# A change to a kernel

A Trainium2 kernel in Tile for eight cores. Each change is traced through the code before it is run; then its result is given, and at the end why.

## The inputs

From the reference program:

~~~python
kernel_name = 'mk_conv_seq_d2_conv_nchw256_258f44'
~~~

The reference program's inputs, by name, type and shape, before any split over the cores:

~~~text
x: bfloat16 [4, 256, 64, 64]
L0_conv_theta_w: bfloat16 [128, 256]
L0_conv_theta_b: bfloat16 [128]
L0_conv_phi_w: bfloat16 [128, 256]
L0_conv_phi_b: bfloat16 [128]
L0_conv_g_w: bfloat16 [128, 256]
L0_conv_g_b: bfloat16 [128]
L0_conv_w_w: bfloat16 [256, 128]
L0_conv_w_b: bfloat16 [256]
L0_conv_gamma: bfloat16 [256]
L0_conv_beta: bfloat16 [256]
L1_conv_theta_w: bfloat16 [32, 256]
L1_conv_theta_b: bfloat16 [32]
L1_conv_phi_w: bfloat16 [32, 256]
L1_conv_phi_b: bfloat16 [32]
L1_conv_g_w: bfloat16 [128, 256]
L1_conv_g_b: bfloat16 [128]
L1_conv_out_w: bfloat16 [256, 128]
L1_conv_out_b: bfloat16 [256]
L1_conv_gamma: bfloat16 [1]
~~~

## The kernel

This version passes the check below.

~~~python
from concourse import mybir
import concourse.bass as bass
from concourse.libnrt import logical_to_physical_core_id, PhysicalAddress, get_dma_mask_from_physical
AF = mybir.ActivationFunctionType
ALU = mybir.AluOpType
AX = mybir.AxisListType
BF = mybir.dt.bfloat16
F32 = mybir.dt.float32
NCH = 8
CW = 256
HALF = 2048.0
FULL = 4096.0
SHIFT = 45.0
def input_shard_spec():
    return {"x": (("core_a", "core_b"), None, "hbm", None)}
def _route(arm, dst_rank):
    r = arm.logical % 8
    base = arm.logical - r
    node = base + dst_rank
    dst = PhysicalAddress.from_phys(logical_to_physical_core_id(node % 128, node // 128, trn_type="TRN2"))
    mask = get_dma_mask_from_physical(arm.pa.phys, dst.phys)
    return dst, mask
def kernel(tc, ins, outs):
    nc = tc.nc
    with tc.sbuf_pool(name="sb", bufs=1) as pool, tc.psum_pool(name="ps", bufs=1) as pp:
        with tc.manual_schedule():
            _body(tc, nc, ins, outs, pool, pp)
def _body(tc, nc, ins, outs, pool, pp):
    out = outs[0]
    def T(shape, dt, name):
        return pool.tile(shape, dt, name=name)
    turn = {}
    def P(tag, shape, dt=F32):
        base, n, step = {"E": (0, 4, 1), "S": (0, 2, 2), "C": (4, 2, 1), "D": (6, 2, 1), "X": (0, 4, 1)}[tag]
        i = turn.get(tag, 0)
        turn[tag] = i + 1
        off = (base + (i % n) * step) * 2048
        return pp.tile(shape, dt, offset=off, bufs=1, name="ps_" + tag)
    def B(bank, shape, dt=F32):
        return pp.tile(shape, dt, offset=bank * 2048, bufs=1, name=f"ps_{bank}")
    V, A, G_, PE, SP = nc.vector, nc.scalar, nc.gpsimd, nc.tensor, nc.sync
    xx = T([128, 2, 2048], BF, "xx")
    xin = ins["x"][0].rearrange("(k p) a b -> p k (a b)", p=128)
    A.dma_start(out=xx[:, :, 256:512], in_=xin[:, :, 256:512])
    for lo, hi in ((0, 256), (512, 1024), (1024, 1536), (1536, 2048)):
        SP.dma_start(out=xx[:, :, lo:hi], in_=xin[:, :, lo:hi])
    wnat = T([128, 3, 256], BF, "wnat")
    for i, nm in enumerate(["phi", "g", "theta"]):
        SP.dma_start(out=wnat[:, i, :], in_=ins[f"L0_conv_{nm}_w"][:, :])
    wonat = T([128, 2, 128], BF, "wonat")
    SP.dma_start(out=wonat[:], in_=ins["L0_conv_w_w"].rearrange("(h p) i -> p h i", p=128))
    rowb = T([1, 2, 128], BF, "rowb")
    SP.dma_start(out=rowb[:, 0, :], in_=ins["L0_conv_phi_b"].rearrange("(o c) -> o c", o=1))
    SP.dma_start(out=rowb[:, 1, :], in_=ins["L0_conv_g_b"].rearrange("(o c) -> o c", o=1))
    g1nat = T([128, 256], BF, "g1nat")
    SP.dma_start(out=g1nat[:], in_=ins["L1_conv_g_w"][:, :])
    ownat = T([128, 2, 128], BF, "ownat")
    SP.dma_start(out=ownat[:], in_=ins["L1_conv_out_w"].rearrange("(h p) i -> p h i", p=128))
    pid = SP.partition_id()
    A.preload_act_table_set("natural_log_exp_and_others")
    ident = T([128, 128], BF, "ident")
    idf = T([128, 128], BF, "idf")
    V.memset(idf[:], 0.0)
    G_.affine_select(out=ident[:], in_=idf[:], compare_op=ALU.not_equal, fill=1.0, base=0,
                     pattern=[[-1, 128]], channel_multiplier=1)
    epsc = T([128, 1], F32, "epsc")
    V.memset(epsc[:], 1e-5)
    rowf = T([1, 2, 128], F32, "rowf")
    V.memset(rowf[:], 0.0)
    shf = T([128, 1], F32, "shf")
    V.memset(shf[:], -SHIFT)
    XT = T([128, 16, 257], BF, "XT")
    V.memset(XT[:, :, 256:257], 1.0)
    ones = T([128, 1], F32, "ones")
    V.memset(ones[:], 1.0)
    w1nat = T([96, 2, 256], BF, "w1nat")
    G_.memset(w1nat[:], 0.0)
    colb = T([128, 9], BF, "colb")
    tb1 = T([128, 1], BF, "tb1")
    G_.memset(tb1[:], 0.0)
    for i, nm in enumerate(["theta", "phi"]):
        for e in range(2):
            G_.dma_start(out=w1nat[64 * e:64 * e + 32, i, :], in_=ins[f"L1_conv_{nm}_w"][:, :])
    G_.dma_start(out=colb[:, 0:1], in_=ins["L0_conv_theta_b"].rearrange("(c o) -> c o", o=1))
    G_.dma_start(out=colb[:, 1:3], in_=ins["L0_conv_gamma"].rearrange("(h c) -> c h", h=2), allow_slow_non_contiguous=True)
    G_.dma_start(out=colb[:, 8:9], in_=ins["L1_conv_gamma"].rearrange("(o c) -> o c", o=1).broadcast_to([128, 1]))
    G_.dma_start(out=colb[:, 3:5], in_=ins["L0_conv_beta"].rearrange("(h c) -> c h", h=2), allow_slow_non_contiguous=True)
    G_.dma_start(out=colb[:, 5:6], in_=ins["L1_conv_g_b"].rearrange("(c o) -> c o", o=1))
    G_.dma_start(out=colb[:, 6:8], in_=ins["L1_conv_out_b"].rearrange("(h c) -> c h", h=2), allow_slow_non_contiguous=True)
    G_.dma_start(out=tb1[0:32, :], in_=ins["L1_conv_theta_b"].rearrange("(c o) -> c o", o=1))
    G_.dma_start(out=tb1[64:96, :], in_=ins["L1_conv_theta_b"].rearrange("(c o) -> c o", o=1))
    colf = T([128, 9], F32, "colf")
    tb1f = T([128, 1], F32, "tb1f")
    gT = T([128, 4, 132], BF, "gT")
    NM = T([128, 2, 97], BF, "NM")
    gamf = colf[:, 8:9]
    G_.tensor_scalar(rowf[:, 0, :], rowb[:, 0, :], HALF, None, ALU.mult)
    G_.memset(gT[:, :, 128:132], 1.0)
    G_.tensor_copy(colf[:], colb[:])
    G_.tensor_copy(tb1f[:], tb1[:])
    kt_rx = T([128, 128], BF, "kt_rx")
    st_rx = T([128, 8, 4], F32, "st_rx")
    phi_rx = T([96, 512], BF, "phi_rx")
    g_rx = T([128, 4, 132], BF, "g_rx")
    ok_rx = T([128, 8, 1], F32, "ok_rx")
    orx = [T([128, 8, 2, CW], BF, f"orx{k}") for k in range(NCH)]
    orx2 = [T([128, 8, 2, CW], BF, f"orx2_{k}") for k in range(NCH)]
    shared = [kt_rx, st_rx, phi_rx, g_rx, ok_rx] + orx + orx2
    with tc.collective(replica_groups=[list(range(8))], shared_outs=[s[:] for s in shared], sems=15 + NCH) as cc:
        def pair_send(dst_ap, src_ap, sem):
            for arm in tc.SwitchCoreId([mybir.EngineType.Pool], n=256):
                dst, mask = _route(arm, (arm.logical % 8) ^ 1)
                cc.remote_dma(dst_ap, src_ap, remote_sem=cc.sems[sem], pid=dst.pnc, routing_id=dst.rid,
                              dma_engine_mask=mask)
                cc.wait_inc(cc.sems[sem], bin(mask).count("1"), acquire=[dst_ap])
        def ctile(shape, dt=F32):
            return P("C", shape, dt)
        def dtile(shape, dt=F32):
            return P("D", shape, dt)
        def stile(shape, dt=F32):
            return P("S", shape, dt)
        def etile(shape, dt=F32):
            return P("E", shape, dt)
        wu = dtile([128, 128], BF)
        for _ in range(16):
            PE.transpose(wu[:], ident[:], ident[:])
        WT = T([128, 2, 384], BF, "WT")
        WoT = T([128, 256], BF, "WoT")
        outT = T([128, 256], BF, "outT")
        W1T = T([128, 2, 320], BF, "W1T")
        GG = []
        def xpose(q):
            ta = P("X", [128, 3, 256], BF)
            tb = P("X", [128, 1, 256], BF)
            for i in range(4):
                for k in range(2):
                    nt = q * 4 + i
                    dst = ta[:, i, k * 128:(k + 1) * 128] if i < 3 else tb[:, 0, k * 128:(k + 1) * 128]
                    PE.transpose(dst, xx[:, k, nt * 128:(nt + 1) * 128], ident[:])
            V.tensor_copy(XT[:, q * 4:q * 4 + 3, 0:256], ta[:])
            A.activation(out=XT[:, q * 4 + 3:q * 4 + 4, 0:256], in_=tb[:], func=AF.Copy)
        def gram(q):
            if q == 0:
                GG.append(ctile([128, 512]))
                GG.append(ctile([128, 512]))
            for i in range(4):
                nt = q * 4 + i
                PE.matmul(GG[0][:, 0:257], lhsT=XT[:, nt, 0:128], rhs=XT[:, nt, :], start=(nt == 0), stop=(nt == 15))
                PE.matmul(GG[1][:, 0:129], lhsT=XT[:, nt, 128:256], rhs=XT[:, nt, 128:257], start=(nt == 0), stop=(nt == 15))
        xpose(0)
        xpose(1)
        gram(0)
        xpose(2)
        gram(1)
        xpose(3)
        for k in range(2):
            wp = dtile([128, 3, 128], BF)
            for i in range(3):
                PE.transpose(wp[:, i, :], wnat[:, i, k * 128:(k + 1) * 128], ident[:])
            A.activation(out=WT[:, k, :], in_=wp[:].rearrange("p a b -> p (a b)"), func=AF.Copy)
        gram(2)
        wp = dtile([128, 2, 128], BF)
        for h in range(2):
            PE.transpose(wp[:, h, :], wonat[:, h, :], ident[:])
        A.activation(out=WoT[:], in_=wp[:].rearrange("p a b -> p (a b)"), func=AF.Copy)
        gram(3)
        G = T([128, 257], BF, "G")
        Gb = T([128, 257], BF, "Gb")
        G10 = T([128, 128], BF, "G10")
        A.activation(out=Gb[:, 128:257], in_=GG[1][:, 0:129], func=AF.Copy)
        V.tensor_copy(G[:], GG[0][:, 0:257])
        th0 = T([128, 2048], BF, "th0")
        thps = {}
        def theta0(q, ks=(0, 1)):
            if 0 in ks:
                thps[q] = etile([128, 512])
            tp = thps[q]
            for k in ks:
                PE.matmul(tp[:], lhsT=WT[:, k, 256:384], rhs=xx[:, k, q * 512:(q + 1) * 512], start=(k == 0), stop=(k == 1))
        def theta0_evac(q):
            A.activation(out=th0[:, q * 512:(q + 1) * 512], in_=thps[q][:], func=AF.Copy)
        def w1(k):
            wp = P("X", [128, 320], BF)
            for i in range(2):
                PE.transpose(wp[:, i * 224:i * 224 + 96], w1nat[:, i, k * 128:(k + 1) * 128], ident[0:96, 0:96])
            PE.transpose(wp[:, 96:224], g1nat[:, k * 128:(k + 1) * 128], ident[:])
            V.tensor_copy(W1T[:, k, :], wp[:])
        phps = []
        gps = {}
        def phi_first(q):
            phps.append(etile([128, 512]))
            for k in range(2):
                PE.matmul(phps[q][0:96, :], lhsT=W1T[:, k, 224:320], rhs=xx[:, k, q * 512:(q + 1) * 512], start=(k == 0), stop=False)
        def g_first(q, bank):
            gps[q] = B(bank, [128, 512])
            for k in range(2):
                PE.matmul(gps[q][:], lhsT=W1T[:, k, 96:224], rhs=xx[:, k, q * 512:(q + 1) * 512], start=(k == 0), stop=False)
        def g_second(q):
            PE.matmul(gps[q][:], lhsT=Qtg[:, 96:224], rhs=th0[:, q * 512:(q + 1) * 512], start=False, stop=True)
        scol = [G[:, 256:257], Gb[:, 256:257]]
        gblk = [[G[:, 0:128], G10[:]], [G[:, 128:256], Gb[:, 128:256]]]
        w1(0)
        w1(1)
        gtr = dtile([128, 128], BF)
        PE.transpose(gtr[:], G[:, 128:256], ident[:])
        A.activation(out=G10[:], in_=gtr[:], func=AF.Copy)
        U = T([128, 2, 128], BF, "U")
        Uth = T([128, 2, 128], BF, "Uth")
        Up = dtile([128, 2, 128])
        def u_mm(dst, m, k, col):
            PE.matmul(dst[:, m, :], lhsT=gblk[m][k], rhs=WT[:, k, col:col + 128], start=(k == 0), stop=(k == 1))
        vps = ctile([1, 256])
        for k in range(2):
            PE.matmul(vps[:], lhsT=scol[k], rhs=WT[:, k, 0:256], start=(k == 0), stop=(k == 1))
        u_mm(Up, 1, 0, 0)
        u_mm(Up, 1, 1, 0)
        u_mm(Up, 0, 0, 0)
        u_mm(Up, 0, 1, 0)
        v2 = T([1, 256], BF, "v2")
        V.tensor_tensor(v2[:], vps[:], rowf[:].rearrange("p a b -> p (a b)"), ALU.add)
        A.activation(out=U[:], in_=Up[:], func=AF.Copy)
        theta0(0)
        theta0_evac(0)
        ktp = ctile([128, 128])
        for k in range(2):
            PE.matmul(ktp[:], lhsT=WT[:, k, 128:256], rhs=U[:, k, :], start=(k == 0), stop=False)
        PE.matmul(ktp[:], lhsT=rowb[:, 1, :], rhs=v2[:, 0:128], start=False, stop=False)
        PE.matmul(ktp[:], lhsT=v2[:, 128:256], rhs=rowb[:, 0, :], start=False, stop=True)
        KT = T([128, 128], BF, "KT")
        V.tensor_scalar(KT[:], ktp[:], 1.0 / FULL, None, ALU.mult)
        pair_send(kt_rx[:], KT[:], 0)
        vtp = ctile([1, 128])
        for k in range(2):
            PE.matmul(vtp[:], lhsT=scol[k], rhs=WT[:, k, 256:384], start=(k == 0), stop=(k == 1))
        Ut = dtile([128, 2, 128])
        for m in range(2):
            for k in range(2):
                u_mm(Ut, m, k, 256)
        A.activation(out=Uth[:], in_=Ut[:], func=AF.Copy)
        vtn = T([1, 128], BF, "vtn")
        vth = T([1, 128], BF, "vth")
        V.tensor_scalar(vtn[:], vtp[:], -1.0 / HALF, None, ALU.mult)
        V.tensor_copy(vth[:], vtp[:])
        mps = ctile([128, 1])
        for k in range(2):
            PE.matmul(mps[:], lhsT=WT[:, k, 256:384], rhs=scol[k], start=(k == 0), stop=(k == 1))
        muc = T([128, 1], BF, "muc")
        V.scalar_tensor_tensor(muc[:], mps[:], 1.0 / HALF, colf[:, 0:1], ALU.mult, ALU.add)
        Pps = dtile([128, 256])
        PE.matmul(Pps[:], lhsT=KT[:], rhs=WoT[:], start=True, stop=False)
        theta0(1)
        theta0_evac(1)
        ttp = ctile([128, 128])
        for k in range(2):
            PE.matmul(ttp[:], lhsT=WT[:, k, 256:384], rhs=Uth[:, k, :], start=(k == 0), stop=False)
        PE.matmul(ttp[:], lhsT=vth[:], rhs=vtn[:], start=False, stop=True)
        theta0(2, (0,))
        Tc = T([128, 128], BF, "Tc")
        V.tensor_scalar(Tc[:], ttp[:], 1.0 / (8.0 * HALF), None, ALU.mult)
        PE.matmul(Pps[:], lhsT=kt_rx[:], rhs=WoT[:], start=False, stop=True)
        Pb = T([128, 256], BF, "Pb")
        V.tensor_copy(Pb[:], Pps[:])
        PTps = dtile([128, 2, 128])
        for h in range(2):
            PE.matmul(PTps[:, h, :], lhsT=WoT[:, h * 128:(h + 1) * 128], rhs=KT[:], start=True, stop=False)
            PE.matmul(PTps[:, h, :], lhsT=WoT[:, h * 128:(h + 1) * 128], rhs=kt_rx[:], start=False, stop=True)
        PT = T([128, 2, 128], BF, "PT")
        A.activation(out=PT[:], in_=PTps[:], func=AF.Copy)
        theta0(2, (1,))
        mub = ctile([128, 4])
        for h in range(2):
            PE.matmul(mub[:, h:h + 1], lhsT=Pb[:, h * 128:(h + 1) * 128], rhs=muc[:], start=True, stop=True)
            PE.matmul(mub[:, 2 + h:3 + h], lhsT=Pb[:, h * 128:(h + 1) * 128], rhs=colb[:, 0:1], start=True, stop=True)
        tpp = dtile([128, 2, 128])
        for h in range(2):
            PE.matmul(tpp[:, h, :], lhsT=Pb[:, h * 128:(h + 1) * 128], rhs=Tc[:], start=True, stop=True)
        theta0(3)
        stat = T([128, 4], F32, "stat")
        mub_s = T([128, 2], F32, "mub_s")
        ptbs = T([128, 2], F32, "ptbs")
        A.activation(out=mub_s[:], in_=mub[:, 0:2], func=AF.Square, scale=0.3535533905932738)
        A.activation(out=stat[:, 2:4], in_=mub[:, 0:2], func=AF.Copy, scale=0.125)
        A.activation(out=ptbs[:], in_=mub[:, 2:4], func=AF.Copy)
        scr = T([128, 128], BF, "scr")
        qc = T([128, 2], F32, "qc")
        for h in range(2):
            V.scalar_tensor_tensor(scr[:], tpp[:, h, :], 1.0, PT[:, h, :], ALU.mult, ALU.mult, accum_out=qc[:, h:h + 1])
        V.tensor_tensor(stat[:, 0:2], qc[:], mub_s[:], ALU.add)
        inc = cc.remote_dma_broadcast_einops(st_rx[:], stat[:], remote_sem=cc.sems[1], repeat="R p f -> S p R f")
        cc.wait_inc(cc.sems[1], inc, acquire=[st_rx[:]])
        theta0_evac(2)
        theta0_evac(3)
        wp = dtile([128, 2, 128], BF)
        for h in range(2):
            PE.transpose(wp[:, h, :], ownat[:, h, :], ident[:])
        A.activation(out=outT[:], in_=wp[:].rearrange("p a b -> p (a b)"), func=AF.Copy, scale=gamf)
        for q in range(4):
            phi_first(q)
        g_first(0, 4)
        g_first(1, 5)
        bs = T([128, 4], F32, "bs")
        V.tensor_reduce(bs[:], st_rx[:].rearrange("p r f -> p f r"), axis=AX.X, op=ALU.add)
        nms = T([128, 2], F32, "nms")
        V.scalar_tensor_tensor(nms[:], bs[:, 2:4], -1.0, bs[:, 2:4], ALU.mult, ALU.mult)
        var = T([128, 2], F32, "var")
        for h in range(2):
            V.tensor_scalar(var[:, h:h + 1], bs[:, h:h + 1], nms[:, h:h + 1], 0.0, ALU.add, ALU.max)
        lnv = T([128, 2], F32, "lnv")
        rstd = T([128, 2], F32, "rstd")
        A.activation(out=lnv[:], in_=var[:], func=AF.Ln, bias=epsc[:])
        A.activation(out=rstd[:], in_=lnv[:], func=AF.Exp, scale=-0.5)
        PTs = T([128, 2, 128], BF, "PTs")
        for h in range(2):
            V.tensor_scalar(PTs[:, h, :], PT[:, h, :], rstd[:, h:h + 1], colf[:, 1 + h:2 + h], ALU.mult, ALU.mult)
        dco = T([128, 2], F32, "dco")
        scl = T([128, 2], F32, "scl")
        dcb = T([128, 2], BF, "dcb")
        G_.tensor_tensor(scl[:], rstd[:], colf[:, 1:3], ALU.mult)
        G_.tensor_tensor(dco[:], ptbs[:], bs[:, 2:4], ALU.subtract)
        G_.tensor_tensor(dco[:], dco[:], scl[:], ALU.mult)
        G_.tensor_tensor(dco[:], dco[:], colf[:, 3:5], ALU.add)
        G_.tensor_copy(dcb[:], dco[:])
        Qp1 = B(7, [128, 96])
        Qp2 = B(6, [128, 224])
        Qphi = T([128, 96], BF, "Qphi")
        Qtg = T([128, 224], BF, "Qtg")
        for h in range(2):
            PE.matmul(Qp1[:], lhsT=PTs[:, h, :], rhs=W1T[:, h, 224:320], start=(h == 0), stop=(h == 1))
        for h in range(2):
            PE.matmul(Qp2[:], lhsT=PTs[:, h, :], rhs=W1T[:, h, 0:224], start=(h == 0), stop=(h == 1))
        V.tensor_copy(Qphi[:], Qp1[:])
        A.activation(out=Qtg[:], in_=Qp2[:], func=AF.Copy)
        phi = T([96, 512], BF, "phi")
        pev = [T([128, 512], BF, f"pev{i}") for i in range(6)]
        pmx = [T([128, 256], BF, f"pmx{i}") for i in range(6)]
        def pool_psum(dst, src):
            V.tensor_reduce(dst.rearrange("p (y x) -> p y x", y=4),
                            src.rearrange("p (y dy x dx) -> p y x dy dx", y=4, dy=2, dx=2), axis=AX.XY, op=ALU.max)
        def phi_second(q):
            PE.matmul(phps[q][0:96, :], lhsT=Qphi[:], rhs=th0[:, q * 512:(q + 1) * 512], start=False, stop=True)
        csum = T([96, 1], F32, "csum")
        negc = T([96, 1], F32, "negc")
        pho = T([97, 512], BF, "pho")
        phr = T([97, 512], BF, "phr")
        def pool_a(i, np_):
            V.tensor_tensor(pmx[i][0:np_], pev[i][0:np_, 0:256], pev[i][0:np_, 256:512], ALU.max)
        def pool_b(dst, i, np_, eng=V):
            w = pmx[i][0:np_].rearrange("p (y dy r) -> p y dy r", y=4, dy=2)
            eng.tensor_tensor(dst.rearrange("p (y r) -> p y r", y=4), w[:, :, 0, :], w[:, :, 1, :], ALU.max)
        def evac_dx(i, src, np_):
            A.activation(out=pev[i][0:np_].rearrange("p (dx r) -> p dx r", dx=2),
                         in_=src.rearrange("p (r dx) -> p dx r", dx=2), func=AF.Copy)
        Wc = T([128, 2, 96], BF, "Wc")
        gpl = T([128, 512], BF, "gpl")
        tha = T([97, 2048], BF, "tha")
        def theta_mm(dst, lo, hi):
            for k in range(2):
                PE.matmul(dst, lhsT=W1T[:, k, 0:96], rhs=xx[:, k, lo:hi], start=(k == 0), stop=False)
            PE.matmul(dst, lhsT=Qtg[:, 0:96], rhs=th0[:, lo:hi], start=False, stop=True)
        def theta_psc(lo, hi, bank):
            tp = B(bank, [128, 512])
            src, dst = tp[0:96, 0:hi - lo], tha[0:96, lo:hi]
            for k in range(2):
                PE.matmul(src, lhsT=Wc[:, k, :], rhs=xx[:, k, lo:hi], start=(k == 0), stop=(k == 1))
            for h in range(2):
                PE.transpose(tp[:, 256:384].bitcast(BF)[:, h * 128:(h + 1) * 128], PTs[:, h, :], ident[:])
            A.activation(out=dst, in_=src, func=AF.Identity, bias=thb[:])
            return tp[:, 256:384].bitcast(BF)
        thb = T([96, 1], F32, "thb")
        gbc = T([128, 1], BF, "gbc")
        for q in range(4):
            phi_second(q)
        cps = B(7, [128, 2 + CW])
        for k in range(2):
            PE.matmul(cps[0:96, 0:1], lhsT=W1T[:, k, 0:96], rhs=dcb[:, k:k + 1], start=(k == 0), stop=(k == 1))
        for k in range(2):
            PE.matmul(cps[:, 1:2], lhsT=W1T[:, k, 96:224], rhs=dcb[:, k:k + 1], start=(k == 0), stop=(k == 1))
        theta_mm(cps[0:96, 2:2 + CW], 0, CW)
        g_second(0)
        g_second(1)
        wct = B(2, [128, 512])
        wcp = wct[:, 0:192].rearrange("p (m a) -> p m a", m=2)
        fps = wct[:, 192:194]
        for m in range(2):
            PE.matmul(wcp[:, m, :], lhsT=wnat[:, 2, m * 128:(m + 1) * 128], rhs=Qtg[:, 0:96], start=True, stop=False)
            PE.matmul(wcp[:, m, :], lhsT=ident[:], rhs=W1T[:, m, 0:96], start=False, stop=True)
        g_first(2, 6)
        g_second(2)
        for i, q in enumerate((0, 2, 3)):
            evac_dx(i, phps[q][0:96, :], 96)
        evac_dx(3, gps[0][:], 128)
        A.activation(out=thb[:], in_=cps[0:96, 0:1], func=AF.Identity, bias=tb1f[0:96, :])
        A.activation(out=tha[0:96, 0:CW], in_=cps[0:96, 2:2 + CW], func=AF.Identity, bias=thb[:])
        A.activation(out=gbc[:], in_=cps[:, 1:2], func=AF.Identity, bias=colf[:, 5:6])
        evac_dx(4, gps[1][:], 128)
        evac_dx(5, gps[2][:], 128)
        fpss = T([128, 2], F32, "fpss")
        fin = T([128, 2], F32, "fin")
        def final_mm():
            for h in range(2):
                PE.matmul(fps[:, h:h + 1], lhsT=outT[:, h * 128:(h + 1) * 128], rhs=gbc[:], start=True, stop=True)
        def final_copy():
            V.tensor_copy(fpss[:], fps)
        def final_bias():
            G_.tensor_scalar(fin[:], colf[:, 6:8], gamf, None, ALU.mult)
            G_.tensor_tensor(fin[:], fin[:], fpss[:], ALU.add)
            G_.tensor_tensor(fin[:], fin[:], dco[:], ALU.add)
        g_first(3, 4)
        pool_psum(phi[:, 128:256], phps[1][0:96, :])
        pool_a(0, 96)
        pool_a(1, 96)
        pool_b(phi[:, 0:128], 0, 96)
        pool_b(phi[:, 256:384], 1, 96)
        pool_a(2, 96)
        V.tensor_reduce(csum[:], phi[:, 0:32], axis=AX.X, op=ALU.add)
        pool_b(phi[:, 384:512], 2, 96)
        pair_send(phi_rx[:], phi[:], 2)
        V.tensor_scalar(negc[:], csum[:], -1.0 / 32.0, None, ALU.mult)
        pool_a(3, 128)
        V.tensor_scalar(pho[0:96, :], phi[:], negc[:], None, ALU.add)
        pool_b(gpl[:, 0:128], 3, 128)
        V.tensor_copy(Wc[:], wcp)
        final_mm()
        V.tensor_scalar(phr[0:96, :], phi_rx[:], negc[:], None, ALU.add)
        pool_a(4, 128)
        final_copy()
        pool_b(gpl[:, 128:256], 4, 128)
        Psc = T([128, 256], BF, "Psc")
        mx = T([128, 4], F32, "mx")
        rl = T([128, NCH, 2], F32, "rl")
        PTl = [T([128, 2, 4, CW], BF, f"PTl{i}") for i in range(2)]
        att = [T([128, 2, 128], BF, f"att{i}") for i in range(2)]
        attT = [T([128, CW], BF, f"attT{i}") for i in range(2)]
        ot = [T([128, 2, CW], BF, f"ot{i}") for i in range(NCH)]
        keys = [pho, phr]
        vals = [gT, g_rx]
        def logits(c, hf, rows=32):
            s = stile([128, 2, 2, CW])
            for u in range(2):
                for e in range(2):
                    rg = 64 * e
                    jt = 2 * u + e
                    PE.matmul(s[:, e, u, :], lhsT=keys[hf][rg:rg + rows, jt * 128:(jt + 1) * 128],
                              rhs=tha[rg:rg + rows, c * CW:(c + 1) * CW], start=True, stop=True)
            return s
        def expo(c, hf, s, bias):
            kw = {"bias": bias} if bias is not None else {}
            A.activation(out=PTl[c % 2][:, hf], in_=s[:].rearrange("p e u i -> p (e u) i"), func=AF.Exp, **kw)
        apss = {}
        def pv_part(c, t, part):
            if c not in apss:
                apss[c] = B(4 + c % 2, [128, 2, 132])
            ap_ = apss[c]
            for hf, jt in ([(0, j) for j in range(4)], [(1, 0), (1, 1)], [(1, 2), (1, 3)])[part]:
                sl = 2 * (jt % 2) + jt // 2
                PE.matmul(ap_[:, t, 0:129], lhsT=PTl[c % 2][:, hf, sl, t * 128:(t + 1) * 128],
                          rhs=vals[hf][:, jt, 0:129], start=(t == 0 and hf == 0 and jt == 0),
                          stop=(t == 1 and hf == 1 and jt == 3))
            if part == 2 and t == 1:
                V.reciprocal(rl[:, c, :].unsqueeze(2), ap_[:, :, 128:129])
                V.tensor_tensor(att[c % 2][:], ap_[:, :, 0:128], rl[:, c, :].unsqueeze(2).broadcast_to([128, 2, 128]), ALU.mult)
        def pv_own(c):
            if c < NCH:
                for t in range(2):
                    pv_part(c, t, 0)
        def pv_other(c):
            for t in range(2):
                for part in (1, 2):
                    pv_part(c, t, part)
        ops = {}
        def out_first(c, slow=False):
            ops[c] = B(7, [128, 2, CW])
            if split(c) and not slow:
                ops1[c] = None
            else:
                ops1.pop(c, None)
        tpps = {}
        def tpose(c, t):
            if t == 0:
                tpps[c] = B(4 + c % 2, [128, 2, 128], BF)
            PE.transpose(tpps[c][:, t, :], att[c % 2][:, t, :], ident[:])
            if t == 1:
                V.tensor_copy(attT[c % 2][:], tpps[c][:].rearrange("p t c -> p (t c)"))
        ops1 = {}
        def out_mm(c, h, last):
            two = c in ops1
            if two and h == 1 and not last:
                ops1[c] = B(6, [128, CW])
            dst = ops1[c][:] if two and h == 1 else ops[c][:, h, :]
            if not last:
                PE.matmul(dst, lhsT=Psc[:, h * 128:(h + 1) * 128], rhs=th0[:, c * CW:(c + 1) * CW], start=(two or h == 0), stop=False)
            else:
                PE.matmul(dst, lhsT=outT[:, h * 128:(h + 1) * 128], rhs=attT[c % 2][:], start=False, stop=(two or h == 1))
        def split(c):
            return c < 8
        def out_x(c):
            PE.matmul(ops1[c][:], lhsT=ident[:], rhs=xx[:, 1, c * CW:(c + 1) * CW], start=False, stop=False)
        def out_evac(c):
            for h in range(2):
                if h == 1 and c in ops1:
                    A.activation(out=ot[c][:, h, :], in_=ops1[c][:], func=AF.Identity, bias=fin[:, h:h + 1])
                else:
                    V.scalar_tensor_tensor(ot[c][:, h, :], ops[c][:, h, :], fin[:, h:h + 1], xx[:, h, c * CW:(c + 1) * CW], ALU.add, ALU.add)
        near = {c: 5 + c if c else 4 for c in range(NCH)}
        far = {c: 15 + c if c else 5 for c in range(NCH)}
        def send(chunks, slow=False):
            for arm in tc.SwitchCoreId([mybir.EngineType.Pool], n=256):
                r = arm.logical % 8
                for c in chunks:
                    if r == 0:
                        if not slow:
                            if c in far:
                                cc.wait_inc(cc.sems[near[c]], 3 * 16, acquire=[orx[c][:, 1:4]])
                                cc.wait_inc(cc.sems[far[c]], 4 * 8, acquire=[orx[c][:, 4:8]])
                            else:
                                cc.wait_inc(cc.sems[near[c]], 3 * 16 + 4 * 8, acquire=[orx[c][:, 1:8]])
                        continue
                    dst, mask = _route(arm, 0)
                    sem = 6 + NCH if slow else far.get(c, near[c]) if r >= 4 else near[c]
                    cc.remote_dma((orx2 if slow else orx)[c][:, r, :, :], ot[c][:], remote_sem=cc.sems[sem], pid=dst.pnc,
                                  routing_id=dst.rid, dma_engine_mask=mask)
        okt = T([128, 2 * NCH], F32, "okt")
        okc = T([128, 1], F32, "okc")
        def flag():
            rlv = rl[:].rearrange("p c t -> p (c t)")
            V.tensor_scalar(okt[:], rlv, 1e-30, None, ALU.is_gt)
            V.scalar_tensor_tensor(okt[:], rlv, 1e28, okt[:], ALU.is_lt, ALU.mult, accum_out=okc[:])
            inc = cc.remote_dma_broadcast_einops(ok_rx[:], okc[:], remote_sem=cc.sems[5 + NCH], repeat="R p f -> S p R f")
            cc.wait_inc(cc.sems[5 + NCH], inc, acquire=[ok_rx[:]])
        def stores(rx):
            ov = out.rearrange("b (h p) y x -> p b h (y x)", p=128)
            with tc.If(pid == 0):
                for c in range(NCH):
                    lo, hi = c * CW, (c + 1) * CW
                    SP.dma_start(out=ov[:, 0, :, lo:hi], in_=ot[c][:])
                    SP.dma_start(out=ov[:, 0, :, 2048 + lo:2048 + hi], in_=rx[c][:, 1, :, :])
                    for b in range(1, 4):
                        dst = ov[:, b, :, :].rearrange("p h (f i) -> p f h i", f=2)[:, :, :, lo:hi]
                        SP.dma_start(out=dst, in_=rx[c][:, 2 * b:2 * b + 2, :, :])
        gtps = {}
        def gt_mm(q, bank, e):
            if e == 0:
                gtps[q] = B(bank, [128, 2, 128], BF)
            PE.transpose(gtps[q][:, e, :], gpl[:, (q + e) * 128:(q + e + 1) * 128], ident[:])
            if e == 1:
                V.tensor_copy(gT[:, q:q + 2, 0:128], gtps[q][:])
        def g_send():
            for arm in tc.SwitchCoreId([mybir.EngineType.Pool], n=256):
                dst, mask = _route(arm, (arm.logical % 8) ^ 1)
                for q, sem in ((0, 3), (2, 7 + NCH)):
                    cc.remote_dma(g_rx[:, q:q + 2, :], gT[:, q:q + 2, :], remote_sem=cc.sems[sem], pid=dst.pnc,
                                  routing_id=dst.rid, dma_engine_mask=mask)
                    cc.wait_inc(cc.sems[sem], bin(mask).count("1"), acquire=[g_rx[:, q:q + 2, :]])
        s0 = logits(0, 0)
        expo(0, 0, s0, shf[:])
        g_second(3)
        pool_a(5, 128)
        pool_psum(gpl[:, 384:512], gps[3][:])
        pool_b(gpl[:, 256:384], 5, 128)
        pst = theta_psc(CW, 512, 5)
        expo(0, 1, logits(0, 1), shf[:])
        thp = {}
        def theta_piece(q, i, evac=True):
            lo, hi = q * 512, (q + 1) * 512
            if i == 0:
                thp[q] = B(6, [128, 512])
            PE.matmul(thp[q][0:96, :], lhsT=Wc[:, i, :], rhs=xx[:, i, lo:hi], start=(i == 0), stop=(i == 1))
            if i == 1 and evac:
                theta_evac(q)
        def theta_evac(q):
            A.activation(out=tha[0:96, q * 512:(q + 1) * 512], in_=thp[q][0:96, :], func=AF.Identity, bias=thb[:])
        for e in range(2):
            gt_mm(0, 7, e)
        theta_piece(1, 0)
        for e in range(2):
            gt_mm(2, 4, e)
        theta_piece(1, 1, False)
        g_send()
        final_bias()
        V.tensor_copy(Psc[:], pst)
        expo(1, 0, logits(1, 0), shf[:])
        theta_evac(1)
        pv_own(0)
        for part in (1, 2):
            for t in range(2):
                pv_part(0, t, part)
        fill = {2: 2, 4: 3}
        def logexp(c, hf):
            if c < NCH:
                expo(c, hf, logits(c, hf), shf[:])
        for c in range(NCH):
            if c:
                pv_other(c)
            if c in fill:
                theta_piece(fill[c], 0)
                theta_piece(fill[c], 1)
            if c == NCH - 1:
                send(range(NCH - 1))
                flag()
            logexp(c + 1, 1)
            out_first(c)
            out_mm(c, 0, False)
            if c not in fill:
                out_mm(c, 1, False)
                if split(c):
                    out_x(c)
            tpose(c, 0)
            tpose(c, 1)
            pv_own(c + 1)
            if c in fill:
                out_mm(c, 1, False)
                if split(c):
                    out_x(c)
            out_mm(c, 0, True)
            out_mm(c, 1, True)
            out_evac(c)
            logexp(c + 2, 0)
        send([NCH - 1])
        stores(orx)
        okp = ctile([1, 8])
        PE.matmul(okp[:], lhsT=ones[:], rhs=ok_rx[:].rearrange("p r f -> p (r f)"), start=True, stop=True)
        oks = T([1, 1], F32, "oks")
        V.tensor_reduce(oks[:], okp[:], axis=AX.X, op=ALU.add)
        bad = T([1, 1], mybir.dt.int32, "bad")
        V.tensor_scalar(bad[:], oks[:], 8.0 * 128 * 2 * NCH - 0.5, None, ALU.is_lt)
        redo = nc.values_load(bad[0:1, 0:1], min_val=0, max_val=1)
        with tc.If(redo):
            G_.memset(NM[:], 0.0)
            for t in (pho, phr):
                G_.memset(t[32:33, :], 1.0)
                G_.memset(t[96:97, :], 1.0)
            for c in range(NCH):
                for t in range(2):
                    s = stile([128, 2, 512])
                    for hf in range(2):
                        PE.matmul(s[:, hf, :], lhsT=tha[0:32, c * CW + t * 128:c * CW + (t + 1) * 128], rhs=keys[hf][0:32, :], start=True, stop=True)
                    V.tensor_reduce(mx[:, t:t + 1], s[:].rearrange("p f j -> p (f j)"), axis=AX.X, op=ALU.max)
                for e in range(2):
                    V.tensor_scalar(NM[:, :, 32 + 64 * e:33 + 64 * e], mx[:, 0:2].unsqueeze(2), -1.0, None, ALU.mult)
                np_ = dtile([128, 2, 128], BF)
                for t in range(2):
                    PE.transpose(np_[0:97, t, :], NM[:, t, :], ident[:])
                npv = np_[:].rearrange("p t c -> p (t c)")
                for rr in (32, 96):
                    V.tensor_copy(tha[rr:rr + 1, c * CW:(c + 1) * CW], npv[rr:rr + 1, :])
                for hf in range(2):
                    expo(c, hf, logits(c, hf, 33), None)
                apss.pop(c)
                pv_own(c)
                pv_other(c)
                tpose(c, 0)
                tpose(c, 1)
                out_first(c, slow=True)
                for last in (False, True):
                    for h in range(2):
                        out_mm(c, h, last)
                out_evac(c)
                send([c], slow=True)
            for arm in tc.SwitchCoreId([mybir.EngineType.Pool], n=256):
                if arm.logical % 8 == 0:
                    cc.wait_inc(cc.sems[6 + NCH], NCH * (3 * 16 + 4 * 8), acquire=[o[:, 1:8] for o in orx2])
            stores(orx2)
~~~

## The check

Each version is built for the chip and then run in the instruction-level simulator with its race detector on. The run must end, and the outputs must be finite and agree with the reference within bounds. A version can fail by a data race, a semaphore race, a deadlock, NaN or inf, wrong values, a read of memory that it has not written, or a refusal by the build. The simulator fills memory that was never written with NaN and refuses most reads of bytes that still belong to an earlier tile. Tile gives a tile its slot at its first write; tiles of one tag take their slots in the order in which the code first writes them, while other ready work may be reordered; a deadlock over slots is found when the kernel is built.

## Change 1, to the kernel above

~~~diff
--- before.py
+++ after.py
@@ -492,7 +492,7 @@
             else:
                 PE.matmul(dst, lhsT=outT[:, h * 128:(h + 1) * 128], rhs=attT[c % 2][:], start=False, stop=(two or h == 1))
         def split(c):
-            return c < 8
+            return c == 0
         def out_x(c):
             PE.matmul(ops1[c][:], lhsT=ident[:], rhs=xx[:, 1, c * CW:(c + 1) * CW], start=False, stop=False)
         def out_evac(c):
@@ -578,8 +578,8 @@
         g_send()
         final_bias()
         V.tensor_copy(Psc[:], pst)
+        theta_evac(1)
         expo(1, 0, logits(1, 0), shf[:])
-        theta_evac(1)
         pv_own(0)
         for part in (1, 2):
             for t in range(2):
@@ -594,27 +594,28 @@
             if c in fill:
                 theta_piece(fill[c], 0)
                 theta_piece(fill[c], 1)
-            if c == NCH - 1:
-                send(range(NCH - 1))
-                flag()
-            logexp(c + 1, 1)
-            out_first(c)
-            out_mm(c, 0, False)
-            if c not in fill:
+            pair = c > 0 and c not in fill
+            def first_half():
+                out_first(c)
+                out_mm(c, 0, False)
                 out_mm(c, 1, False)
                 if split(c):
                     out_x(c)
+            if pair:
+                first_half()
+            logexp(c + 1, 1)
+            if pair:
+                logexp(c + 2, 0)
+            else:
+                first_half()
             tpose(c, 0)
             tpose(c, 1)
             pv_own(c + 1)
-            if c in fill:
-                out_mm(c, 1, False)
-                if split(c):
-                    out_x(c)
             out_mm(c, 0, True)
             out_mm(c, 1, True)
             out_evac(c)
-            logexp(c + 2, 0)
+            if not pair:
+                logexp(c + 2, 0)
         send([NCH - 1])
         stores(orx)
         okp = ctile([1, 8])
~~~

### Trace

1. Hunks in order.
- `split(c)` becomes `c == 0`. It alters which chunks use the second output PSUM tile in bank 6, `out_x`, and the ScalarE half of `out_evac`.
- `theta_evac(1)` moves above `expo(1, 0, logits(1, 0), ...)`. It touches bank 6 (`thp[1]`) and `tha[0:96, 512:1024]`.
- In the chunk loop, `if c == NCH - 1: send(range(NCH - 1)); flag()` is deleted. It touches `orx[0..6]`, the `near`/`far` semaphores, `okt`, `okc`, `ok_rx` and `cc.sems[5 + NCH]`.
- The first half of the output product becomes `first_half()`. For `pair` chunks it comes before `logexp(c + 1, 1)`, and `logexp(c + 2, 0)` moves ahead of `tpose`. This touches bank 7, S banks 0-3 and `PTl`.

2. Split. For c = 0, `out_first(0)` sets `ops1[0] = None`, so `two` is true. `out_mm(0, 1, False)` then takes bank 6 with `start=True`, `out_x(0)` adds the residual, and the last product stops the group. `out_evac(0)` uses ScalarE for h = 1.
For c = 1, `ops1.pop(c, None)` leaves `two` false. h = 0 starts with `start=True` on bank 7 columns 0-255, and h = 1 uses `start=False` on columns 256-511. Could h = 1 add to old data? The h = 0 matmul clears the bits of the whole 2 KiB bank over all four quadrants, as the Trainium skill states on its PSUM page. The first h = 1 matmul therefore overwrites and the later one adds. Both halves then go through `V.scalar_tensor_tensor`, which adds `xx[:, h, ...]` itself, so the residual is counted once. That operand set has one PSUM tensor and one SBUF tensor, which is legal on VectorE.

3. Bank 6. Its users are `thp[1]`, then `ops1[0]`, then `thp[2]` at c = 2 and `thp[3]` at c = 4. With `theta_evac(1)` earlier, `thp[1]` is read before `ops1[0]` is written. `ops1[0]` is read in `out_evac(0)`, before c = 2. The tile dependencies order each reuse, and no program-order inversion appears.

4. The moved `theta_evac(1)`. Its inputs are `thp[1]`, finished by `theta_piece(1, 1, False)`, and `thb`, written much earlier. Its output, columns 512:1024, holds chunks 2 and 3. `logits(1, 0)` reads columns 256:512 and is untouched. `theta_psc(CW, 512, 5)` supplied those. Nothing here breaks.

5. Which chunks are pairs? `fill` has keys 2 and 4, so `pair` holds for c = 1, 3, 5, 6, 7. Exponentials by hand:
- c = 0: `logexp(1,1)`, later `logexp(2,0)`.
- c = 1: `logexp(2,1)`, `logexp(3,0)`.
- c = 2: `logexp(3,1)`, later `logexp(4,0)`.
- c = 3: `logexp(4,1)`, `logexp(5,0)`.
- c = 4: `logexp(5,1)`, later `logexp(6,0)`.
- c = 5: `logexp(6,1)`, `logexp(7,0)`.
- c = 6: `logexp(7,1)`; c = 7: none.

Every chunk gets both halves once. Columns for chunks 4 and 5 come from `theta_piece(2, ...)` at c = 2, before `logexp(4,0)`. Those for 6 and 7 come at c = 4, before `logexp(6,0)`.

6. Does the earlier `logexp(3, 0)` overwrite something still needed? It writes `PTl[1][:, 0]`, which held chunk 1's own half. `pv_own(1)` ran in iteration 0, and `pv_other(1)`, which reads only `PTl[1][:, 1]`, ran at the top of iteration 1. At c = 5, `logexp(7,0)` writes `PTl[1][:, 0]`, whose chunk 5 data was read by `pv_own(5)` in iteration 4. No live data is lost. The S tiles alternate banks 0-1 and 2-3, each read by its `expo` in issue order, so TensorE waits only on ScalarE work already issued.

7. Banks 4, 5 and 7. `apss[c]` and `tpps[c]` share bank `4 + c % 2`; `att` is computed by VectorE in `pv_other(c)` before `tpose(c, 0)`. `pv_own(c + 1)` uses the other bank. Bank 7 for chunk c + 1 is first written after `out_evac(c)` is issued. For a pair chunk, `first_half()` waits for that evacuation, which waits for TensorE work before it. No cycle forms.
The closure `first_half` is called inside its own iteration, so `c` has the current value.

8. The deleted send. Which call now sends chunks 0 to 6? The added lines contain no `send`. What remains is `send([NCH - 1])` after the loop and `send([c], slow=True)` inside `tc.If(redo)`. The first covers only c = 7, with `near[7] = 12` and `far[7] = 22`. The second targets `orx2`, not `orx`.
So on core 0 nothing ever writes `orx[0]` to `orx[6]`, slots 1:8, and the `cc.wait_inc(... acquire=[orx[c][:, 1:4]])` lines for them are gone too. Sends and waits vanish together, so no wait is left hanging.

9. Who reads those bytes? `stores(orx)` runs under `pid == 0` for `c in range(NCH)`: `SP.dma_start(out=ov[:, 0, :, 2048 + lo:2048 + hi], in_=rx[c][:, 1, :, :])` and `in_=rx[c][:, 2 * b:2 * b + 2, :, :]`. At c = 0 the first of these reads `orx[0][:, 1]`, allocated by `T(...)`, never memset, never received. The bytes are unwritten and the simulator holds NaN there.
Listing the tiles in `shared_outs` makes them remote destinations; no printed line shows it filling them.

10. The deleted flag. `def flag()` remains, but no call is left. `okc` and `ok_rx` are therefore never written. After the stores, every core runs `PE.matmul(okp[:], lhsT=ones[:], rhs=ok_rx[:]...)`, which reads `ok_rx`, 8 unwritten fp32 columns. This is unconditional, outside any `tc.If`, so the fault is met on all eight cores on any schedule.
Following it on: the sum would be NaN, `bad` would come from a compare with NaN, and `redo` would be decided by that. If `redo` were taken, `stores(orx2)` would rewrite the results, but the read has already happened.

11. Weighing. The reordering of the loop closes at every place tried: banks 4-7, `PTl`, `tha` and accumulation bits. The lost block does not. Two reads of memory without a writer follow with certainty: `ok_rx` by the matmul, and `orx[0..6]` by the output DMAs. No wait without an increment remains, so a hang is not expected. Whether the checker names this at the read itself, or as NaN in PSUM or the output, is the remaining doubt; the read comes before its consequence. The forecast is a failure by a read of never-written memory, with NaN the next likeliest report.

Verdict before the run: it reads memory that it has not written, or goes out of bounds (chance of passing: 2 in 100).

### Result

The version read memory that it had not written, or went out of bounds.

~~~text
concourse.bass_interp.WorkerFailure: Worker process crashed during simulation: 1 (exit code 1), 2 (exit code 1), 5 (exit code 1), 6 (exit code 1)
Worker 1 raised RuntimeError: Attempt to read data for sbuf tensor orx0_170 (id: 31) accessed memory that's uninitialized
(The other workers' errors are in this exception's `raised`, and on stderr.)
~~~

## Trying a fix

Steps 8 and 9 found this fault: `orx0_170`, named by worker 1, is `orx[0]`, left unfilled without `send(range(NCH - 1))`. Step 10's `flag()` is missing beside it, so `ok_rx` lacks a writer too. Both calls return after `pv_other(7)`, where every `rl` column exists.

~~~diff
--- before.py
+++ after.py
@@ -595,4 +595,7 @@
                 theta_piece(fill[c], 0)
                 theta_piece(fill[c], 1)
+            if c == NCH - 1:
+                send(range(NCH - 1))
+                flag()
             pair = c > 0 and c not in fill
             def first_half():
~~~

At c = 7 chunks 0 to 6 have been evacuated and `rl` is complete, so both calls have their inputs. Each chunk is sent once, and chunk 7 keeps its later call. The changed split and the earlier exponentials remain; bank 7 now holds both halves for c = 1 to 7. A second fault hidden there is the only risk, and the bank, `PTl` and bit accounting found none. Chance of passing: 93 in 100.

The patched version passed the check.

The pass confirms that restoring both calls before `pair = c > 0 and c not in fill` cures the fault; no run tested `send` or `flag` alone, and the patched version was not run on a chip. It gives up only the deletion: the new `split`, the earlier `theta_evac(1)` and `first_half()` stay. By the code, both calls could also stand after the loop, before `send([NCH - 1])`; that placement was not run.

## Why change 1 failed

The rule that decides the case is the check's own: the simulator fills never-written memory with NaN, and a DMA's read of such SBUF bytes fails the version. Before the change, `send(range(NCH - 1))` gave `orx[0]` to `orx[6]` on core 0 their writers, and its `acquire=` lists made core 0's later reads wait for them.

A chip would be harmed too (not run): seven of eight chunks of the other cores' results would be stored from leftover SBUF bytes, and `redo` would be decided by leftover bytes. Only a `redo` taken by chance on all eight cores could rewrite the whole output.

The trace in hindsight. The forecast before the first run was right, for the right cause.

Two side statements are false. Step 3, "Its users are `thp[1]`, then `ops1[0]`": bank 6 is also used earlier by `Qp2`, `gps[2]` and the "D" tiles. Step 7, "`att` is computed by VectorE in `pv_other(c)`": for c = 0 it comes from `pv_part(0, t, part)` before the loop. Neither affects the finding.

The result settles step 11's doubt: the refusal comes at a read, not as NaN in PSUM or the output. The `ok_rx` read of step 10 appears in no printed message, so it rests on the code. The patched version does not have it, since `flag()` is back, and its pass agrees with the trace's finding that the reordered loop holds under the check.

To carry over. When a loop body is rewritten, search for every call that the removed lines made, such as `send` and `flag` here, and check that each receive buffer still has a writer before its reader. If the declared waits go with the call, nothing else writes the SBUF buffer and a DMA reads it, the loss shows as an unwritten read and not as a hang.
